# A change to a kernel

A Trainium2 kernel in raw Bass. Each change is traced through the code before it is run; then its result is given, and at the end why.

## The inputs

From the reference program:

~~~python
kernel_name = 'mk_vit_tower_d1_tok_img256_r4_2e78d6'
~~~

The reference program's inputs, by name, type and shape:

~~~text
x: float32 [4, 64, 64, 64]
L0_tok_qkv_w: float32 [192, 64]
L0_tok_qkv_b: float32 [192]
L0_tok_proj_w: float32 [64, 64]
L0_tok_proj_b: float32 [64]
L0_attn_norm_w: float32 [64]
L0_attn_in_proj_w: float32 [256, 64]
L0_attn_conv_w: float32 [128, 1, 4]
L0_attn_conv_b: float32 [128]
L0_attn_A_log: float32 [128, 16]
L0_attn_projB_w: float32 [16, 128]
L0_attn_projC_w: float32 [16, 128]
L0_attn_projDelta_w: float32 [128, 128]
L0_attn_projDelta_b: float32 [128]
L0_attn_D: float32 [128]
L0_attn_out_proj_w: float32 [64, 128]
L0_ffn_router_w1: float32 [64, 32]
L0_ffn_router_b1: float32 [32]
L0_ffn_router_w2: float32 [32, 6]
L0_ffn_router_b2: float32 [6]
L0_ffn_expert_w1: float32 [6, 64, 64]
L0_ffn_expert_b1: float32 [6, 64]
L0_ffn_expert_w2: float32 [6, 64, 64]
L0_ffn_expert_b2: float32 [6, 64]
L0_ffn_expert_w3: float32 [6, 64, 64]
L0_ffn_expert_b3: float32 [6, 64]
~~~

## The kernel

This version passes the check below. Parts that the changes do not touch are left out, as marked.

~~~python
from contextlib import ExitStack
import numpy as np
import concourse.bass as bass
from concourse import mybir
F32 = mybir.dt.float32
F32R = mybir.dt.float32r
BF16 = mybir.dt.bfloat16
ALU = mybir.AluOpType
ACT = mybir.ActivationFunctionType
X_AXIS = mybir.AxisListType.X
B, IMG, C = 4, 64, 64
HEADS, HD, WIN = 8, 8, 8
L = IMG * IMG
CH = 1024
NCH = B * L // CH
PER_IMAGE = L // CH
BAND = 512
NW = IMG // WIN
DI, NS, TAPS = 128, 16, 4
GD = 128 // NS
NU = DI // GD
E, EP, RH = 6, 3, 32
LN_EPS = 1e-5
RMS_EPS = 1.1920929e-07
SCALE = HD ** -0.5
ROOT = C ** -0.5
KEPT = [("ident", 128), ("wq", 128), ("wq2", 128), ("wk", 128), ("wk2", 128), ("wv", 128), ("bias_qk", 4),
# ... lines 28 to 32 left out
ONCE = [("bv_rep", 128), ("wp_row", 64), ("normw", 1), ("conv_in", 128), ("conv_tap", 256), ("z_in", 128),
        ("d_skip", 1), ("a_log", NU), ("rb1", 1), ("rw2", E)]
APART = [("eb3", NW * C)]
PACKED = KEPT + ONCE + APART
SELECT = [("unit_sel", 8 * 128), ("w_sel", EP * 128)]
def columns(plan):
    at, out = 0, {}
    for name, n in plan:
        out[name] = (at, at + n)
        at += n
    return out, at
COL, N_PACKED = columns(PACKED)
SEL, N_SELECT = columns(SELECT)
N_KEPT = sum(n for _, n in KEPT)
N_ONCE = sum(n for _, n in ONCE)
A_USES = [("xT", 0), ("k", 1), ("q", 0), ("k2", 1), ("q2", 0), ("v0", 0), ("v1", 1), ("S0", 0), ("S1", 0)]
for _w in range(NW):
    A_USES += [(f"P{_w}", 0)] + ([(f"S{_w + 2}", 0)] if _w + 2 < NW else [])
A_USES += [(f"T{_w}", 1) for _w in range(NW)] + [("oT", 0), ("proj", 1)]
B_USES = [(n, int(n == "z1")) for n in ("n0", "n1", "conv0", "conv1", "z0", "z1", "d0", "d1", "c0", "c1")]
PAIRED = (0, 3, 1, 4, 2, 5)
W_USES = [(f"wb_{_j}", 0) for _j in PAIRED]
G_USES = [(f"{_n}_{_e}", 0) for _e in range(EP) for _n in ("h1", "h2")]
F_USES = [(n, 0) for n in ("mo", "fT", "r", "lg", "h1_0", "h2_0", "h1_1", "h2_1", "h1_2", "h2_2", "wT", "outT", "out")]
LAYERS = ("h1_0", "h2_0", "h1_1", "h2_1", "h1_2", "h2_2")
LAYERS_PE = {15 + _i: _n for _i, _n in enumerate(LAYERS)}
LAYERS_ACT = {16 + _i: _n for _i, _n in enumerate(LAYERS)}
SLOTS = 2 * NU
AT = {"S": [9 + 2 * _w for _w in range(NW)], "max": [11 + 2 * _w for _w in range(NW)],
      "T": [12 + 2 * _w for _w in range(NW)], "P": [13 + 2 * _w for _w in range(NW)]}
class Signal:
    def __init__(self, sem, per):
        self.sem, self.per = sem, per
    def at(self, chunk, k):
        return max(chunk * self.per + k, 0)
class Use:
    def __init__(self, bank, filled, drained, index):
        self.bank, self.index = bank, index
        self.fills, self.drains = filled, drained
        self.filled, self.drained = filled.sem, drained.sem
    def opens(self, chunk):
        return self.drains.at(chunk, self.index)
    def full(self, chunk):
        return self.fills.at(chunk, self.index + 1)
    def empty(self, chunk):
        return self.drains.at(chunk, self.index + 1)
def tower(nc, x, packed, select, out):
    with ExitStack() as ctx:
        def sb(name, shape, dt=F32):
            return ctx.enter_context(nc.sbuf_tensor(name, shape, dt))
        def sem(name):
            return ctx.enter_context(nc.semaphore(name))
        def sig(name, per):
            return Signal(sem(name), per)
        psum = [ctx.enter_context(nc.psum_tensor(f"bank{i}", [128, 512], F32)) for i in range(8)]
        decay_ps, b_ps, y_ps = psum[0:2], psum[2], psum[3]
        def bank_uses(stage, uses, first):
            count = [sum(b == bank for _, b in uses) for bank in range(max(b for _, b in uses) + 1)]
            signals = [(Signal(sem(f"{stage}_filled{b}"), n), Signal(sem(f"{stage}_drained{b}"), n))
                       for b, n in enumerate(count)]
            return {name: Use(psum[first + b], *signals[b], [n for n, x in uses if x == b].index(name))
                    for name, b in uses}
        A = bank_uses("a", A_USES, 4)
        Bk = bank_uses("b", B_USES, 6)
        W = bank_uses("w", W_USES, 6)
        G = bank_uses("g", G_USES, 6)
        F = bank_uses("f", F_USES, 7)
        delta_dram = nc.dram_tensor("delta_rows", (NCH * DI, CH), F32).ap()
        xdel_dram = nc.dram_tensor("xdel_rows", (NCH * DI, CH), F32).ap()
# ... lines 102 to 107 left out
        d_col = sb("d_col", [128, 1])
        a_neg = sb("a_neg", [128, NU])
        h_bias = sb("h_bias", [128, C])
        rw2_2 = sb("rw2_2", [2 * RH, 2 * E])
# ... lines 112 to 123 left out
        att = sb("att", [128, NW, C])
        attT = xT
        hid = sb("hid", [128, NW, C])
        cen = sb("cen", [128, NW, C])
        sq = sb("sq", [128, NW, C])
        lnx = cen
        xn = sq
        h_ln = sb("h_ln", [128, 2, NW, C])
        st_a = sb("st_a", [128, 20, NW])
        xnT = sb("xnT", [128, 3 + CH])
        xz = sb("xz", [128, 2, 4, BAND])
        delta, ex_d, ln_d, xdel = (sb(n, [128, CH]) for n in ("delta", "ex_d", "ln_d", "xdel"))
        c_rep = sb("c_rep", [128, CH])
        dl = sb("dl", [128, 4, BAND])
        xd = sb("xd", [128, 8, BAND])
        hs = sb("hs", [128, 4, BAND])
        hc = sb("hc", [128, 8, BAND])
        state = sb("state", [128, NU])
        y_gated = sb("y_gated", [128, NW, 2, 64])
        h1 = sb("h1", [128, NW, C])
        fcen = sb("fcen", [128, NW, C])
        fsq = sb("fsq", [128, NW, C])
        fn = fsq
        st_f = sb("st_f", [128, 20, NW])
        rt = sb("rt", [128, 14, NW, E])
        w_parts = sb("w_parts", [128, NW, 2, E], F32R)
        fT = sb("fT", [128, 512])
        rh = sb("rh", [2 * RH, 512])
        wT = sb("wT", [4 * E, 512], F32R)
        eb3_2 = sb("eb3_2", [4 * E, 2, C])
        ew3_x = sb("ew3_x", [128, EP * C])
# ... lines 155 to 161 left out
        def col(name, a=0, b=None):
            lo, hi = COL[name]
            lo2, hi2 = lo + a, hi if b is None else lo + b
            if lo >= N_KEPT:
                return once[:, lo2 - N_KEPT:hi2 - N_KEPT]
            return wts[:, lo2:hi2]
        def rows(name, n, a=0, b=None):
            return col(name, a, b)[0:n]
        loaded, staged, placed, opened = sem("loaded"), sem("staged"), sem("placed"), sem("opened")
        setup_pe, setup_act, setup_dve, setup_pool = sem("setup_pe"), sem("setup_act"), sem("setup_dve"), sem("setup_pool")
# ... lines 172 to 176 left out
        rec_ready = sig("rec_ready", 1)
        att_ready = sig("att_ready", 1)
        ln1_dve = sig("ln1_dve", 2)
        ln1_act = sig("ln1_act", 7)
        ln1_pool = sig("ln1_pool", 15)
        tail_kept = sig("tail_kept", 1)
        silu_ready = sig("silu_ready", 1)
        soft_act = sig("soft_act", 2)
        soft_dve = sig("soft_dve", 1)
        soft_pool = sig("soft_pool", 8)
        kept = sig("kept", 32)
        dl_in = [sig(f"dl_in{i}", SLOTS // 4 * 16) for i in range(4)]
        xd_in = [sig(f"xd_in{i}", SLOTS // 8 * 16) for i in range(8)]
        b_full = sig("b_full", 2)
        decayed = sig("decayed", SLOTS)
        injected = sig("injected", SLOTS)
        scanned = sig("scanned", SLOTS)
        weighted = sig("weighted", SLOTS)
        stated = sig("stated", SLOTS // 2)
        y_quads = sig("y_quads", 8)
        gated = sig("gated", 2)
        skipped = sig("skipped", 2)
        ln2_dve = sig("ln2_dve", 2)
        ln2_act = sig("ln2_act", 4)
        ln2_pool = sig("ln2_pool", 7)
        route_dve = sig("route_dve", 12)
        route_pool = sig("route_pool", 13)
        route_act = sig("route_act", 2)
        stored = sig("stored", 16 * 16)
        def past(k):
            return k >= 0
        def group(n):
            u = n % NU
            return 4 * (u % 4) + u // 4
        def has(k):
            return 0 <= k < NCH
        def ahead(c, n, k):
            at = (c, n + k) if n + k < SLOTS else (c + 1, n + k - SLOTS)
            return at if has(at[0]) else None
        def attention_at(c, n):
            return (c + 3, n - 8) if n >= 8 else (c + 2, n + 24)
        def run(eng, body):
            for c in range(-3, NCH + 2):
                body(c, c % 2)
        block = ctx.enter_context(nc.Block())
        @block.sync
        def _(sp):
            def load(k):
                if past(k - 1):
                    sp.wait_ge(A["xT"].filled, A["xT"].full(k - 1))
                src = x[bass.ts(k, 2 * WIN), :, :].rearrange("(t i) j h -> (i j) t h", i=2)
                for half in range(2):
                    sp.dma_start(xin[:, half::2, :], src[:, 4 * half:4 * half + 4, :]).then_inc(x_in.sem, 16)
            def rows_of(dram, k, g, h):
                at = dram[bass.ds(k * DI + GD * g, GD), BAND * h:BAND * h + BAND]
                return at.unsqueeze(0).to_broadcast([NS, GD, BAND])
            def spread_delta(k, n):
                if n >= 4 or past(k - 1):
                    sp.wait_ge(decayed.sem, decayed.at(k, n - 3))
                sp.dma_start(dl[:, n % 4, :], rows_of(delta_dram, k, group(n), n // NU)).then_inc(dl_in[n % 4].sem, 16)
            def spread_xdel(k, n):
                if n == 0:
                    sp.wait_ge(kept.sem, kept.at(k, 32))
                elif n >= 8 or past(k - 1):
                    sp.wait_ge(scanned.sem, scanned.at(k, n - 7))
                sp.dma_start(xd[:, n % 8, :], rows_of(xdel_dram, k, group(n), n // NU)).then_inc(xd_in[n % 8].sem, 16)
            def heads(k, first, last):
                if first == 0:
                    sp.wait_ge(roped.sem, roped.at(k, 1))
                for i in range(first, last):
                    half, h = i % 2, HEADS // 2 + i // 2
                    p = slice(64 * half + HD * h, 64 * half + HD * h + HD)
                    sp.dma_start(k_heads[p, :, h, :], rot[p, 1, :].rearrange("p (w j) -> p w j", w=NW))\
                      .then_inc(heads_in.sem, 16)
            def queries(k):
                sp.wait_ge(roped.sem, roped.at(k, 2))
                for half in range(2):
                    p, other = slice(64 * half, 64 * half + 64), slice(64 - 64 * half, 128 - 64 * half)
                    sp.dma_start(q_diag[p, :, 64 * half:64 * half + 64],
                                 rot[other, 0, :].rearrange("p (w i) -> p w i", w=NW)).then_inc(heads_in.sem, 16)
            def keep(k, which):
                dram, src, done = ((delta_dram, delta, 6), (xdel_dram, xdel, 8))[which]
                sp.wait_ge(soft_pool.sem, soft_pool.at(k, done))
                sp.dma_start(dram[bass.ts(k, DI), :], src[:, :]).then_inc(kept.sem, 16)
            def store(k, first, last):
                if first == 0:
                    sp.wait_ge(F["out"].drained, F["out"].empty(k))
                for i in range(first, last):
                    par, r = i // WIN, i % WIN
                    dst = out[bass.ts(k * 2 + par, WIN), :, :].rearrange("i (w j) h -> i j w h", w=NW)
                    sp.dma_start(dst[r], res[8 * i:8 * i + 8, :, :]).then_inc(stored.sem, 16)
# ... lines 268 to 318 left out
                sp.dma_start(eb2_x[p, :], packed[other, lo:hi], allow_slow_non_contiguous=True).then_inc(placed, 16)
                lo, hi = COL["rw2"]
            run(sp, body)
            sp.wait_ge(stored.sem, stored.at(NCH - 1, 256))
        @block.tensor
        def _(pe):
            ident = col("ident")
            def turn(to, src, unit, waits):
                if waits:
                    return pe.matmul(to, src, unit, start=True, stop=True)
                return pe.transpose(to, src, unit)
            def spread_b(k, q, h):
                if h == 0:
                    pe.wait_ge(silu_ready.sem, silu_ready.at(k, 1))
                if h or past(k - 1):
                    pe.wait_ge(injected.sem, injected.at(k, NU * h))
                pe.matmul(b_ps[:, :], col("wb"), xz[:, q, h, :], start=True, stop=True).then_inc(b_full.sem, 1)
            def collect(k, q, quad):
                h, i = quad // 4, quad % 4
                if i == 0:
                    pe.wait_ge(skipped.sem, skipped.at(k, h + 1))
                for g in range(4):
                    n = 4 * quad + g
                    pe.wait_ge(weighted.sem, weighted.at(k, n + 1))
                    last = pe.matmul(y_ps[32 * g:32 * g + 32, :], col("y_sel", 32 * i, 32 * i + 32), hc[:, n % 8, :],
                                     start=False, stop=True, skip_group_check=True)
                last.then_inc(y_quads.sem, 1)
            def fill(use, k):
                if use.index or past(k - 1):
                    pe.wait_ge(use.drained, use.opens(k))
            def keys_queries(k, names, weights):
                uses = [A[name] for name in names]
                for use in uses:
                    fill(use, k)
                if names[0] == "k":
                    pe.wait_ge(A["xT"].drained, A["xT"].empty(k))
                for crossed, use in enumerate(uses):
                    for half in range(2):
                        p, to = slice(64 * half, 64 * half + 64), 64 * (half ^ crossed)
                        last = pe.matmul(use.bank[to:to + 64, :], col(weights[crossed], 64 * half, 64 * half + 64)[p], xT[p, :],
                                         start=True, stop=True)
                    last.then_inc(use.filled, 1)
            def attend_first(k, s):
                if s == 1:
                    keys_queries(k, ("k", "q"), ("wk", "wq"))
                if s == 3:
                    keys_queries(k, ("k2", "q2"), ("wk2", "wq2"))
                if s in AT["T"]:
                    turned(k, AT["T"].index(s))
                if s in AT["P"]:
                    values(k, AT["P"].index(s))
            def attend(k, s):
                if s == 0:
                    use = A["xT"]
                    fill(use, k)
                    pe.wait_ge(x_in.sem, x_in.at(k, 32))
                    for i in range(4):
                        last = turn(use.bank[:, 128 * i:128 * i + 128], xin[:, 2 * i:2 * i + 2, :], ident, i == 0)
                    last.then_inc(use.filled, 1)
                for v in range(2):
                    if s == 5 + v:
                        use = A[f"v{v}"]
                        fill(use, k)
                        for i in range(4):
                            w = 4 * v + i
                            for half in range(2):
                                last = pe.matmul(use.bank[64 * half:64 * half + 64, 64 * i:64 * i + 64],
                                                 xT[:, 64 * w:64 * w + 64], col("wv", 64 * half, 64 * half + 64),
                                                 start=True, stop=True)
                        last.then_inc(use.filled, 1)
                if s in AT["S"]:
                    scores(k, AT["S"].index(s))
                if s == 30:
                    use = A["oT"]
                    fill(use, k)
                    pe.wait_ge(att_ready.sem, att_ready.at(k, 1))
                    for i in range(4):
                        last = pe.transpose(use.bank[:, 128 * i:128 * i + 128], att[:, 2 * i:2 * i + 2, :], ident)
                    last.then_inc(use.filled, 1)
                if s == 31:
                    use = A["proj"]
                    fill(use, k)
                    pe.wait_ge(A["oT"].drained, A["oT"].empty(k))
                    for i in range(4):
                        last = pe.matmul(use.bank[:, 128 * i:128 * i + 128], attT[:, 128 * i:128 * i + 128], col("wp"),
                                         start=True, stop=True)
                    last.then_inc(use.filled, 1)
            def scores(k, w):
                use = A[f"S{w}"]
                fill(use, k)
                if w == 0:
                    pe.wait_ge(heads_in.sem, heads_in.at(k, 160))
                    pe.wait_ge(heads_act.sem, heads_act.at(k, HEADS // 2))
                pe.matmul(use.bank[:, :], q_diag[:, w, :], k_heads[:, w, :, :], start=True, stop=True)\
                  .then_inc(use.filled, 1)
            def turned(k, w):
                use = A[f"T{w}"]
                fill(use, k)
                pe.wait_ge(shift_ready.sem, shift_ready.at(k, w + 1))
                for hp in range(4):
                    at = slice(128 * hp, 128 * hp + 128)
                    pe.matmul(use.bank[:, at], k_heads[:, w, 2 * hp:2 * hp + 2, :], q_diag[:, w, :], start=True, stop=True)
                    last = pe.matmul(use.bank[:, at], shift[:, w % 2, 2 * hp:2 * hp + 2, :], ident_b[:, :],
                                     start=False, stop=True, skip_group_check=True)
                last.then_inc(use.filled, 1)
# ... lines 424 to 469 left out
            def from_x(k, q, name, wt, h):
                use = Bk[name]
                fill(use, k)
                pe.matmul(use.bank[:, :], col(wt), xz[:, q, h, :], start=True, stop=True).then_inc(use.filled, 1)
            def second(k, q, n):
                if n == 0:
                    if past(k - 2):
                        pe.wait_ge(W["wb_5"].drained, W["wb_5"].empty(k - 2))
                    from_x(k, q, "c1", "wc", 1)
            def experts(k, n):
                if n == 4:
                    use = F["mo"]
                    fill(use, k)
                    pe.wait_ge(gated.sem, gated.at(k, 2))
                    for w in range(NW):
                        last = pe.matmul(use.bank[:, C * w:C * w + C], y_gated[:, w, :, :], col("w_out"),
                                         start=True, stop=True)
                    last.then_inc(use.filled, 1)
                if n == 12:
                    use = F["fT"]
                    fill(use, k)
                    if has(k + 2):
                        pe.wait_ge(Bk["z1"].drained, Bk["z1"].empty(k + 2))
                    pe.wait_ge(ln2_pool.sem, ln2_pool.at(k, 7))
                    for i in range(4):
                        last = pe.transpose(use.bank[:, 128 * i:128 * i + 128], fn[:, 2 * i:2 * i + 2, :], ident)
                    last.then_inc(use.filled, 1)
                if n == 13:
                    use = F["r"]
                    fill(use, k)
                    pe.matmul(use.bank[0:2 * RH, :], col("rw1"), fT[:, :], start=True, stop=True).then_inc(use.filled, 1)
                if n == 14:
                    use = F["lg"]
                    fill(use, k)
                    for i in range(4):
                        last = pe.matmul(use.bank[:, 2 * E * i:2 * E * i + 2 * E], rh[:, 128 * i:128 * i + 128],
                                         rw2_2[:, :], start=True, stop=True)
                    last.then_inc(use.filled, 1)
                if n == 23:
                    use = F["wT"]
                    fill(use, k)
                    pe.wait_ge(route_pool.sem, route_pool.at(k, 13))
                    for i in range(4):
                        last = pe.transpose(use.bank[0:4 * E, 128 * i:128 * i + 128],
                                            w_parts[:, 2 * i:2 * i + 2, :, :].bitcast(F32), ident)
                    last.then_inc(use.filled, 1)
                if n == 26:
                    use = F["outT"]
                    fill(use, k)
                    for s in range(2):
                        pe.matmul(use.bank[64 * s:64 * s + 64, :], eb3_2[:, s, :], wT[:, :].bitcast(F32),
                                  start=True, stop=True)
                for e, slot in enumerate((27, 29, 31)):
                    if n == slot:
                        layer3(k, e)
                if n == SLOTS + 2:
                    use = F["out"]
                    fill(use, k)
                    for i in range(4):
                        last = pe.transpose(use.bank[:, 128 * i:128 * i + 128], outT[:, 128 * i:128 * i + 128], ident)
                    last.then_inc(use.filled, 1)
            def weights(k, n, before, chunk):
                if 24 <= n < 24 + 2 * EP:
                    j = PAIRED[n - 24]
                    use = W[f"wb_{j}"]
                    fill(use, k)
                    if n == 24:
                        pe.wait_ge(before.drained, before.empty(chunk))
                        pe.wait_ge(F["wT"].drained, F["wT"].empty(k))
                    pe.matmul(use.bank[:, :], w_sel[:, j, :], wT[:, :], start=True, stop=True)\
                      .then_inc(use.filled, 1)
            def layers(k, n, before):
                name = LAYERS_PE.get(n)
                if name:
                    what, e = name.split("_")
                    if what == "h1":
                        layer1(k, int(e), before)
                    else:
                        layer2(k, int(e))
            def layer1(k, e, before):
                uses = F[f"h1_{e}"], G[f"h1_{e}"]
                for use in uses:
                    fill(use, k)
                if e == 0 and before:
                    pe.wait_ge(before[0].drained, before[0].empty(before[1]))
                for s, use in enumerate(uses):
                    p, at = slice(64 * s, 64 * s + 64), 128 * (EP * s + e)
                    pe.matmul(use.bank[:, :], col("ew1", at, at + 128)[p], fT[p, :], start=True, stop=True)\
                      .then_inc(use.filled, 1)
            def layer2(k, e):
                uses = F[f"h2_{e}"], G[f"h2_{e}"]
                for use in uses:
                    fill(use, k)
                for s, use in enumerate(uses):
                    for par in range(2):
                        p, to, at = slice(64 * par, 64 * par + 64), 64 * (par ^ s), 128 * e + 64 * par
                        last = pe.matmul(use.bank[to:to + 64, :], col("ew2", at, at + 64)[p], e1[p, s, :],
                                         start=True, stop=True)
                    last.then_inc(use.filled, 1)
            def layer3(k, e):
                use = F["outT"]
                pe.wait_ge(W[f"wb_{e + EP}"].drained, W[f"wb_{e + EP}"].empty(k))
                for s in range(2):
                    w3 = ew3_x[:, C * e:C * e + C] if s else col("ew3", C * e, C * e + C)
                    last = pe.matmul(use.bank[64 * s:64 * s + 64, :], w3, ew[:, EP * s + e, :],
                                     start=False, stop=True, skip_group_check=True)
                if e == EP - 1:
                    last.then_inc(use.filled, 1)
# ... lines 578 to 606 left out
            pe.wait_ge(loaded, 32)
            pe.matmul(y_ps[:, :], ident, wts[:, 0:BAND], start=True, stop=True).then_inc(opened, 1)
            pe.matmul(b_ps[:, 0:C], rows("bv_rep", 65), rows("wp_row", 65), start=True, stop=True)\
              .then_inc(setup_pe, 1)
# ... lines 611 to 616 left out
        def _(act):
            def tables(name):
                act.preload_act_table_set(name)
            def copy(out_, in_):
                return act.activation(out_, in_, ACT.Copy)
            def decay(k, n):
                g = group(n)
                act.wait_ge(dl_in[n % 4].sem, dl_in[n % 4].at(k, 16 * (n // 4) + 16))
                if n > 1 or past(k - 1):
                    act.wait_ge(scanned.sem, scanned.at(k, n - 1))
                act.activation(decay_ps[n % 2][:, :], dl[:, n % 4, :], ACT.Exp, scale=a_neg[:, g:g + 1])\
                   .then_inc(decayed.sem, 1)
            def values_out(k, s):
# ... lines 630 to 634 left out
                if s in AT["P"]:
# ... lines 636 to 638 left out
                    if w == 0 and past(k - 1):
                        act.wait_ge(att_ready.sem, att_ready.at(k - 1, 1))
                    copy(pv[:, w, :, :], use.bank[:, 0:72].rearrange("p (h c) -> p h c", h=HEADS)).then_inc(use.drained, 1)
            def attend(k, s):
                if s == 0:
                    use = A["xT"]
                    act.wait_ge(use.filled, use.full(k))
                    copy(xT[:, :].rearrange("p (w i j) -> p w i j", w=NW, i=WIN),
                         use.bank[:, :].rearrange("p (i w j) -> p w i j", w=NW, i=WIN)).then_inc(use.drained, 1)
                for v in range(2):
                    if s == 5 + v:
                        use = A[f"v{v}"]
                        act.wait_ge(use.filled, use.full(k))
                        for half in range(2):
                            p = slice(64 * half, 64 * half + 64)
                            last = copy(v_diag[p, 4 * v:4 * v + 4, :, 9 * half:9 * half + 8],
                                        use.bank[p, 0:256].rearrange("p (w g c) -> p w g c", w=4, g=8))
                        last.then_inc(use.drained, 1)
                if s == 30:
                    use = A["oT"]
                    act.wait_ge(use.filled, use.full(k))
                    copy(attT[:, :], use.bank[:, :]).then_inc(use.drained, 1)
            def inv_root(k, st, v, which, half, to, mine, first):
                act.activation(st[:, to, :], st[:, v, :], ACT.Ln, bias=eps[:, which:which + 1]).then_inc(mine.sem, 1)
                act.activation(st[:, half, :], st[:, v, :], ACT.Identity, bias=eps[:, which + 2:which + 3], scale=-0.5)\
                   .then_inc(mine.sem, 1)
                act.wait_ge(mine.sem, mine.at(k, first))
                act.activation(st[:, to + 1, :], st[:, to, :], ACT.Exp, scale=-0.5).then_inc(mine.sem, 1)
            def normalize(k, n):
                if n == 11:
                    act.wait_ge(ln1_pool.sem, ln1_pool.at(k, 2))
                    act.activation(sq[:, :, :], cen[:, :, :], ACT.Square, scale=ROOT).then_inc(ln1_act.sem, 1)
                if n == 15:
                    act.wait_ge(ln1_dve.sem, ln1_dve.at(k, 2))
                    inv_root(k, st_a, 2, 0, 3, 4, ln1_act, 2)
                if n == 24:
                    act.wait_ge(ln1_pool.sem, ln1_pool.at(k, 8))
                    inv_root(k, st_a, 14, 1, 11, 12, ln1_act, 5)
            def prepare(k, q, n):
# ... lines 678 to 696 left out
                for h in range(2):
# ... lines 698 to 704 left out
                    if n == 6 + h:
                        use = Bk[f"z{h}"]
                        act.wait_ge(use.filled, use.full(k))
                        copy(xz[:, q, 2 + h, :], use.bank[:, :]).then_inc(use.drained, 1)
                if n == 8:
                    tables("silu_and_others")
# ... lines 711 to 713 left out
                for h in range(2):
                    if n == 10 + h:
                        use = Bk[f"d{h}"]
                        at = slice(BAND * h, BAND * h + BAND)
                        act.wait_ge(use.filled, use.full(k))
                        if h == 0 and past(k - 1):
                            act.wait_ge(soft_pool.sem, soft_pool.at(k - 1, 8))
                            act.wait_ge(kept.sem, kept.at(k - 1, 32))
                        act.activation(delta[:, at], use.bank[:, :], ACT.Relu, bias=col("delta_b"))
                        act.activation(ex_d[:, at], use.bank[:, :], ACT.Abs, bias=col("delta_b")).then_inc(use.drained, 1)
                if n == 12:
                    act.wait_ge(Bk["d1"].drained, Bk["d1"].empty(k))
                    act.activation(ex_d[:, :], ex_d[:, :], ACT.Exp, scale=-1.0).then_inc(soft_act.sem, 1)
                    act.wait_ge(soft_act.sem, soft_act.at(k, 1))
                    act.activation(ln_d[:, :], ex_d[:, :], ACT.Ln, bias=1.0).then_inc(soft_act.sem, 1)
                if n == 22:
                    rep(k, "c0", 0)
            def second(k, q, n):
                if n == 1:
                    rep(k, "c1", 1)
                if n in (4, 20):
                    skip(k, q, n // 20)
            def skip(k, q, h):
                if h or past(k - 1):
                    act.wait_ge(gated.sem, gated.at(k, h))
                else:
                    act.wait_ge(opened, 1)
                act.activation(y_ps[:, :], xz[:, q, h, :], ACT.Identity, scale=d_col[:, :]).then_inc(skipped.sem, 1)
            def rep(k, name, h):
                use = Bk[name]
                act.wait_ge(use.filled, use.full(k))
                if past(k - 1):
                    act.wait_ge(weighted.sem, weighted.at(k - 1, NU * h + NU))
                copy(c_rep[:, BAND * h:BAND * h + BAND], use.bank[:, :]).then_inc(use.drained, 1)
            def experts(k, n):
                if n == 7:
                    act.wait_ge(ln2_pool.sem, ln2_pool.at(k, 2))
                    act.activation(fsq[:, :, :], fcen[:, :, :], ACT.Square, scale=ROOT).then_inc(ln2_act.sem, 1)
                if n == 9:
                    act.wait_ge(ln2_dve.sem, ln2_dve.at(k, 2))
                    inv_root(k, st_f, 2, 0, 3, 4, ln2_act, 2)
                if n == 12:
                    use = F["fT"]
                    act.wait_ge(use.filled, use.full(k))
                    copy(fT[:, :], use.bank[:, :]).then_inc(use.drained, 1)
                if n == 13:
                    use = F["r"]
                    act.wait_ge(use.filled, use.full(k))
                    act.activation(rh[:, :], use.bank[0:2 * RH, :], ACT.Relu, bias=rb1_2[:, :]).then_inc(use.drained, 1)
                if n == 16:
                    act.wait_ge(route_pool.sem, route_pool.at(k, 1))
                    act.activation(rt[:, 2, :, :], rt[:, 1, :, :], ACT.Exp).then_inc(route_act.sem, 1)
                if n == 21:
                    act.wait_ge(route_pool.sem, route_pool.at(k, 6))
                    act.activation(st_f[:, 14, :], st_f[:, 13, :], ACT.Exp).then_inc(route_act.sem, 1)
                if n == 23:
                    use = F["wT"]
                    act.wait_ge(use.filled, use.full(k))
                    copy(wT[:, :], use.bank[0:4 * E, :]).then_inc(use.drained, 1)
                if n == SLOTS + 1:
                    use = F["outT"]
                    act.wait_ge(use.filled, use.full(k))
                    copy(outT[:, :], use.bank[:, :]).then_inc(use.drained, 1)
            def layers(k, n):
                name = LAYERS_ACT.get(n)
# ... lines 779 to 789 left out
            def heads(k, s):
                if s in (5, 6):
                    for h in (2 * s - 10, 2 * s - 9):
                        if h == 0:
                            act.wait_ge(roped.sem, roped.at(k, 1))
                        act.activation(k_heads[:, :, h, :], rot[:, 1, :].rearrange("p (w j) -> p w j", w=NW), ACT.Copy,
                                       scale=col("headmask", h, h + 1)).then_inc(heads_act.sem, 1)
            def shift_out(k, s):
                if s in AT["max"]:
                    w = AT["max"].index(s)
                    act.wait_ge(A[f"S{w}"].drained, A[f"S{w}"].empty(k))
                    copy(shift[:, w % 2, :, :], neg_max[:, w % 2, :].unsqueeze(2).to_broadcast([128, HEADS, 64]))\
                        .then_inc(shift_ready.sem, 1)
            def body(c, odd):
                for n in range(SLOTS):
# ... lines 805 to 817 left out
                    if has(c - 2):
                        experts(c - 2, SLOTS + n)
                    if has(k):
                        attend(k, s)
# ... lines 822 to 824 left out
                    if has(c + 2):
                        normalize(c + 2, n)
            act.wait_ge(loaded, 32)
            act.activation(a_neg[:, :], col("a_log"), ACT.Exp).then_inc(setup_act, 1)
            act.wait_ge(setup_act, 1)
            act.activation(a_neg[:, :], a_neg[:, :], ACT.Copy, scale=-1.0).then_inc(setup_act, 1)
            act.wait_ge(setup_act, 2)
            tables("natural_log_exp_and_others")
            act.wait_ge(placed, 192)
            act.wait_ge(setup_pool, 15)
            act.wait_ge(setup_dve, 11)
            run(act, body)
        @block.vector
        def _(dve):
            def feed(k, n):
                h = n // NU
                dve.wait_ge(xd_in[n % 8].sem, xd_in[n % 8].at(k, 16 * (n // 8) + 16))
                if n % NU == 0:
                    dve.wait_ge(b_full.sem, b_full.at(k, h + 1))
                dve.tensor_tensor(xd[:, n % 8, :], xd[:, n % 8, :], b_ps[:, :], ALU.mult).then_inc(injected.sem, 1)
            def scan(k, n):
                u = n % NU
                dve.wait_ge(injected.sem, injected.at(k, n + 1))
                dve.wait_ge(decayed.sem, decayed.at(k, n + 1))
                if n > 3 or past(k - 1):
                    dve.wait_ge(weighted.sem, weighted.at(k, n - 3))
                    dve.wait_ge(stated.sem, stated.at(k, n // 2 - 1))
                dve.tensor_tensor_scan(hs[:, n % 4, :], decay_ps[n % 2][:, :], xd[:, n % 8, :],
                                       state[:, u:u + 1], ALU.mult, ALU.add).then_inc(scanned.sem, 1)
            def gated_out(k, q, h):
                order = "p (i w j) -> p w i j"
                dve.wait_ge(y_quads.sem, y_quads.at(k, 4 * h + 4))
                if h == 0 and past(k - 1):
                    dve.wait_ge(F["mo"].filled, F["mo"].full(k - 1))
                dve.tensor_tensor(y_gated[:, :, h, :].rearrange("p w (i j) -> p w i j", i=8),
                                  y_ps[:, :].rearrange(order, i=8, w=8),
                                  xz[:, q, 2 + h, :].rearrange(order, i=8, w=8), ALU.mult)\
                   .then_inc(gated.sem, 1)
            def maxima(k, s):
                if s in AT["max"]:
                    w = AT["max"].index(s)
                    use = A[f"S{w}"]
                    dve.wait_ge(use.filled, use.full(k))
                    dve.tensor_reduce(neg_max[:, w % 2, :], use.bank[:, :].rearrange("p (h j) -> p h j", h=HEADS),
                                      X_AXIS, ALU.max, negate=True).then_inc(use.drained, 1)
            def attend(k, s):
                for at, i, name, tab, b in ((2, 1, "k", "cos", 2), (2, 0, "q", "cos", 0), (3, 3, "k2", "sin", 3), (3, 2, "q2", "sin", 1)):
                    if s == at:
                        use = A[name]
                        dve.wait_ge(use.filled, use.full(k))
                        if name == "k" and past(k - 1):
                            dve.wait_ge(heads_in.sem, heads_in.at(k - 1, 160))
                            dve.wait_ge(heads_act.sem, heads_act.at(k - 1, HEADS // 2))
                        dve.scalar_tensor_tensor(
                            out=rot[:, i, :].rearrange("p (w i) -> p w i", w=NW),
                            in0=use.bank[:, :].rearrange("p (w i) -> p w i", w=NW), scalar=col("bias_qk", b, b + 1),
                            in1=col(tab).unsqueeze(1).to_broadcast([128, NW, 64]),
                            op0=ALU.add, op1=ALU.mult).then_inc(use.drained, 1)
                if s == 29:
                    dve.wait_ge(A["P7"].drained, A["P7"].empty(k))
                    if past(k - 1):
                        dve.wait_ge(att_ready.sem, att_ready.at(k - 1, 1))
                    dve.reciprocal(rec[:, :, :].unsqueeze(3), pv[:, :, :, HD:HD + 1]).then_inc(rec_ready.sem, 1)
# ... lines 888 to 903 left out
            def prepare(k, n):
                if n == 13:
                    dve.wait_ge(soft_act.sem, soft_act.at(k, 1))
                    if past(k - 1):
                        dve.wait_ge(kept.sem, kept.at(k - 1, 32))
                    dve.tensor_scalar(xdel[:, :], ex_d[:, :], 1.0, -1.0, ALU.add, ALU.add).then_inc(soft_dve.sem, 1)
            def experts(k, q, n):
                st, done = st_f, ln2_dve
                if n == 5:
                    use = F["mo"]
                    dve.wait_ge(use.filled, use.full(k))
                    dve.wait_ge(ln1_pool.sem, ln1_pool.at(k, 15))
                    dve.tensor_tensor(h1[:, :, :], use.bank[:, :].rearrange("p (w h) -> p w h", w=NW), h_ln[:, q, :, :], ALU.add)\
                       .then_inc(use.drained, 1)
                    dve.wait_ge(F["mo"].drained, F["mo"].empty(k))
                    dve.tensor_reduce(st[:, 0, :], h1[:, :, :], X_AXIS, ALU.add).then_inc(done.sem, 1)
                if n == 8:
                    dve.wait_ge(ln2_act.sem, ln2_act.at(k, 1))
                    dve.tensor_reduce(st[:, 2, :], fsq[:, :, :], X_AXIS, ALU.add).then_inc(done.sem, 1)
                if 15 <= n < 23:
                    route(k, n)
                if 25 <= n < 25 + 2 * EP:
                    j = PAIRED[n - 25]
                    use = W[f"wb_{j}"]
                    dve.wait_ge(use.filled, use.full(k))
                    dve.tensor_tensor(ew[:, j, :], ew[:, j, :], use.bank[:, :], ALU.mult).then_inc(use.drained, 1)
                if n == SLOTS + 3:
                    use = F["out"]
                    dve.wait_ge(use.filled, use.full(k))
                    if past(k - 1):
                        dve.wait_ge(stored.sem, stored.at(k - 1, 256))
                    dve.tensor_tensor(res[:, :, :], use.bank[:, :].rearrange("p (w h) -> p w h", w=NW), h1[:, :, :],
                                      ALU.add).then_inc(use.drained, 1)
            def route(k, n):
                st, done = st_f, route_dve
                def over(src, to, op):
                    dve.tensor_reduce(st[:, to, :], rt[:, src, :, :], X_AXIS, op).then_inc(done.sem, 1)
# ... lines 941 to 997 left out
            dve.tensor_copy(d_col[:, :], col("d_skip")).then_inc(setup_dve, 1)
            dve.tensor_scalar(conv_w[:, 0, :], col("conv_in"), col("normw"), None, ALU.mult).then_inc(setup_dve, 1)
            dve.tensor_scalar(z_w[:, :], col("z_in"), col("normw"), None, ALU.mult).then_inc(setup_dve, 1)
            dve.wait_ge(setup_dve, 7)
            dve.tensor_tensor(conv_w[:, 1, :], conv_w[:, 0, :], col("conv_tap", 128, 256), ALU.mult)\
# ... lines 1003 to 1006 left out
            dve.wait_ge(setup_pe, 1)
            dve.tensor_copy(h_bias[:, :], b_ps[:, 0:C]).then_inc(setup_dve, 1)
            dve.wait_ge(setup_dve, 11)
            dve.wait_ge(setup_pool, 15)
            run(dve, body)
        @block.gpsimd
        def _(pool):
            def const(i):
                return eps[:, i:i + 1].to_broadcast([128, NW])
            def center(k, src, st, dst, done):
                pool.tensor_tensor(st[:, 1, :], st[:, 0, :], const(4), ALU.mult).then_inc(done.sem, 1)
                pool.wait_ge(done.sem, done.at(k, 1))
                pool.tensor_tensor(dst[:, :, :], src[:, :, :], st[:, 1, :].unsqueeze(2).to_broadcast([128, NW, C]),
                                   ALU.subtract).then_inc(done.sem, 1)
            def refine(k, st, w, r0, tmp, dst, done, first):
                pool.tensor_tensor(st[:, tmp, :], st[:, r0, :], st[:, r0, :], ALU.mult).then_inc(done.sem, 1)
                pool.wait_ge(done.sem, done.at(k, first + 1))
                pool.tensor_tensor(st[:, tmp + 1, :], st[:, tmp, :], st[:, w, :], ALU.mult).then_inc(done.sem, 1)
                pool.wait_ge(done.sem, done.at(k, first + 2))
                pool.tensor_tensor(st[:, tmp, :], st[:, tmp + 1, :], const(5), ALU.add).then_inc(done.sem, 1)
                pool.wait_ge(done.sem, done.at(k, first + 3))
                pool.tensor_tensor(st[:, dst, :], st[:, tmp, :], st[:, r0, :], ALU.mult).then_inc(done.sem, 1)
                pool.wait_ge(done.sem, done.at(k, first + 4))
            def scale(k, src, r, dst, done):
                pool.tensor_tensor(dst[:, :, :], src[:, :, :], r.unsqueeze(2).to_broadcast([128, NW, C]),
                                   ALU.mult).then_inc(done.sem, 1)
            def weigh(k, n):
                h = n // NU
                pool.wait_ge(scanned.sem, scanned.at(k, n + 1))
                if n % NU == 0:
                    pool.wait_ge(Bk[f"c{h}"].drained, Bk[f"c{h}"].empty(k))
                if n >= 8 or past(k - 1):
                    pool.wait_ge(y_quads.sem, y_quads.at(k, n // 4 - 1))
                pool.tensor_tensor(hc[:, n % 8, :], hs[:, n % 4, :], c_rep[:, BAND * h:BAND * h + BAND], ALU.mult)\
                    .then_inc(weighted.sem, 1)
                if n % 2:
                    u, last = n % NU, hs[:, n % 4 - 1:n % 4 + 1, BAND - 1]
                    if h == 0:
                        pool.tensor_copy(state[:, u - 1:u + 1], last).then_inc(stated.sem, 1)
                    else:
                        pool.tensor_tensor(state[:, u - 1:u + 1], last,
                                           col("keep", k + 1, k + 2).to_broadcast([128, 2]), ALU.mult)\
                            .then_inc(stated.sem, 1)
            def attend(k, s):
                for at, i, names in ((4, 1, ("k", "k2")), (4, 0, ("q", "q2"))):
                    if s == at:
                        for name in names:
                            pool.wait_ge(A[name].drained, A[name].empty(k))
                        pool.tensor_tensor(rot[:, i, :], rot[:, i, :], rot[:, 2 + i, :], ALU.add).then_inc(roped.sem, 1)
                if s == 29:
                    pool.wait_ge(rec_ready.sem, rec_ready.at(k, 1))
                    pool.tensor_tensor(att[:, :, :].rearrange("p w (h c) -> p w h c", h=HEADS), pv[:, :, :, 0:HD],
                                       rec[:, :, :].unsqueeze(3).to_broadcast([128, NW, HEADS, HD]), ALU.mult)\
                        .then_inc(att_ready.sem, 1)
            def normalize(k, n):
                if n == 10:
                    pool.wait_ge(ln1_dve.sem, ln1_dve.at(k, 1))
                    center(k, hid, st_a, cen, ln1_pool)
                if n == 23:
                    pool.wait_ge(ln1_act.sem, ln1_act.at(k, 4))
                    refine(k, st_a, 3, 5, 7, 6, ln1_pool, 2)
                    pool.tensor_tensor(st_a[:, 9, :], st_a[:, 2, :], st_a[:, 6, :], ALU.mult).then_inc(ln1_pool.sem, 1)
                    pool.wait_ge(ln1_pool.sem, ln1_pool.at(k, 7))
                    pool.tensor_tensor(st_a[:, 14, :], st_a[:, 9, :], st_a[:, 6, :], ALU.mult).then_inc(ln1_pool.sem, 1)
                    scale(k, cen, st_a[:, 6, :], lnx, ln1_pool)
                if n == 25:
# ... lines 1073 to 1075 left out
            def prepare(k, q, n):
                if n == 6:
                    if past(k - 2):
                        pool.wait_ge(F["mo"].drained, F["mo"].empty(k - 2))
                    pool.tensor_tensor(h_ln[:, q, :, :], hid[:, :, :], lnx[:, :, :], ALU.add).then_inc(ln1_pool.sem, 1)
# ... lines 1081 to 1096 left out
            def experts(k, n):
                if n == 6:
                    pool.wait_ge(ln2_dve.sem, ln2_dve.at(k, 1))
                    center(k, h1, st_f, fcen, ln2_pool)
                if n == 11:
                    pool.wait_ge(ln2_act.sem, ln2_act.at(k, 4))
                    refine(k, st_f, 3, 5, 7, 6, ln2_pool, 2)
                    scale(k, fcen, st_f[:, 6, :], fn, ln2_pool)
                route(k, n)
            def route(k, n):
                st, done = st_f, route_pool
                wide = [128, NW, E]
                def wide_of(slot):
                    return st[:, slot, :].unsqueeze(2).to_broadcast(wide)
                def step(to, a, b, op):
                    pool.tensor_tensor(to, a, b, op).then_inc(done.sem, 1)
                def after(k_done):
                    pool.wait_ge(done.sem, done.at(k, k_done))
                def row(i):
                    return rt[:, i, :, :]
# ... lines 1117 to 1123 left out
                if n == 18:
                    pool.wait_ge(route_dve.sem, route_dve.at(k, 5))
                    step(row(5), row(4), rev, ALU.mult)
                if n == 19:
                    pool.wait_ge(route_dve.sem, route_dve.at(k, 7))
                    step(row(11), row(6), eps[:, 6:7].unsqueeze(2).to_broadcast(wide), ALU.mult)
                    after(4)
                    step(row(7), row(11), row(3), ALU.add)
                if n == 20:
                    pool.wait_ge(route_dve.sem, route_dve.at(k, 9))
                    step(st[:, 13, :], st[:, 17, :], st[:, 16, :], ALU.subtract)
                    step(row(9), row(8), rev, ALU.mult)
                if n == 21:
                    pool.wait_ge(route_act.sem, route_act.at(k, 2))
                    step(st[:, 15, :], st[:, 14, :], const(7), ALU.add)
                if n == 22:
                    pool.wait_ge(route_dve.sem, route_dve.at(k, 11))
                    step(row(11), row(10), wide_of(14), ALU.mult)
                    after(9)
                    step(row(12), row(11), row(6), ALU.add)
                    after(10)
                    pool.wait_ge(route_dve.sem, route_dve.at(k, 12))
                    step(row(13), row(12), wide_of(18), ALU.mult)
                    after(11)
                    step(w_parts[:, :, 0, :], row(13), eps[:, 7:8].unsqueeze(2).to_broadcast(wide), ALU.mult)
                    after(12)
                    step(w_parts[:, :, 1, :], row(13), w_parts[:, :, 0, :].bitcast(F32), ALU.subtract)
            def body(c, odd):
                for n in range(SLOTS):
                    k, s = attention_at(c, n)
                    if has(c):
                        weigh(c, n)
                    if has(c - 1):
                        experts(c - 1, n)
                    if has(k):
                        attend(k, s)
                    if has(c + 2):
                        normalize(c + 2, n)
                    if has(c + 1):
                        prepare(c + 1, 1 - odd, n)
            pool.memset(staging[0:4 * E, :], 0.0).then_inc(setup_pool, 1)
            pool.memset(q_diag[:, :, :], 0.0).then_inc(setup_pool, 1)
            pool.memset(v_diag[:, :, :, :], 0.0).then_inc(setup_pool, 1)
            pool.memset(k_heads[:, :, :, :], 0.0).then_inc(setup_pool, 1)
            for half in range(2):
                pool.wait_ge(setup_pool, 3 + half)
                pool.memset(v_diag[64 * half:64 * half + 64, :, :, 9 * half + 8:9 * half + 9], 1.0)\
                    .then_inc(setup_pool, 1)
# ... lines 1172 to 1178 left out
def pack(v):
    w = np.zeros((128, N_PACKED), np.float32)
    s = np.zeros((128, N_SELECT), np.float32)
    def put(name, a, row=0, at=0):
        lo = COL[name][0] + at
        w[row:row + a.shape[0], lo:lo + a.shape[1]] = a
# ... lines 1185 to 1191 left out
        at = 64 * half
# ... lines 1193 to 1201 left out
    for ch in range(128):
        c = ch % HD
        ang = pos * freq[(c % 4) // 2]
        ang = np.repeat(ang, WIN) if c < 4 else np.tile(ang, WIN)
# ... lines 1206 to 1258 left out
def kernel(**inputs):
    import concourse.bacc as bacc
    from concourse.bass_utils import run_bass_kernel_spmd
    v = {name: np.ascontiguousarray(a) for name, a in inputs.items()}
    packed, select = pack(v)
    arrays = {"x": v["x"].reshape(B * IMG, IMG, C), "packed": packed, "select": select}
    nc = bacc.Bacc("TRN2", target_bir_lowering=False, num_devices=1)
    args = [nc.dram_tensor(f"in_{n}_dram", a.shape, F32, kind="ExternalInput").ap() for n, a in arrays.items()]
    out = nc.dram_tensor("out_dram", (B * IMG, IMG, C), F32, kind="ExternalOutput").ap()
    tower(nc, *args, out)
    r = run_bass_kernel_spmd(nc, [{f"in_{n}_dram": a for n, a in arrays.items()}], core_ids=[0])
    return r.results[0]["out_dram"].reshape(B, L, C)
~~~

## The check

Each version is built for the chip and then run in the instruction-level simulator with its race detector on. The run must end, and the outputs must be finite and agree with the reference within bounds. A version can fail by a data race, a semaphore race, a deadlock, NaN or inf, wrong values, a read of memory that it has not written, or a refusal by the build. The simulator fills memory that was never written with NaN and refuses most reads of bytes that still belong to an earlier tile.

## Change 1, to the kernel above

~~~diff
--- before.py
+++ after.py
@@ -60,6 +60,7 @@
 SLOTS = 2 * NU
 AT = {"S": [9 + 2 * _w for _w in range(NW)], "max": [11 + 2 * _w for _w in range(NW)],
       "T": [12 + 2 * _w for _w in range(NW)], "P": [13 + 2 * _w for _w in range(NW)]}
+POOL_UNITS = (24, 26, 28, 30)
 class Signal:
     def __init__(self, sem, per):
         self.sem, self.per = sem, per
@@ -136,6 +137,7 @@
         c_rep = sb("c_rep", [128, CH])
         dl = sb("dl", [128, 4, BAND])
         xd = sb("xd", [128, 8, BAND])
+        b_sb = sb("b_sb", [128, BAND])
         hs = sb("hs", [128, 4, BAND])
         hc = sb("hc", [128, 8, BAND])
         state = sb("state", [128, NU])
@@ -189,7 +191,9 @@
         xd_in = [sig(f"xd_in{i}", SLOTS // 8 * 16) for i in range(8)]
         b_full = sig("b_full", 2)
         decayed = sig("decayed", SLOTS)
-        injected = sig("injected", SLOTS)
+        injected = sig("injected", SLOTS - len(POOL_UNITS))
+        pool_injected = sig("pool_injected", len(POOL_UNITS))
+        b_copied = sig("b_copied", 1)
         scanned = sig("scanned", SLOTS)
         weighted = sig("weighted", SLOTS)
         stated = sig("stated", SLOTS // 2)
@@ -210,6 +214,8 @@
             return 4 * (u % 4) + u // 4
         def has(k):
             return 0 <= k < NCH
+        def by_dve(n):
+            return n - sum(u < n for u in POOL_UNITS)
         def ahead(c, n, k):
             at = (c, n + k) if n + k < SLOTS else (c + 1, n + k - SLOTS)
             return at if has(at[0]) else None
@@ -331,7 +337,9 @@
                 if h == 0:
                     pe.wait_ge(silu_ready.sem, silu_ready.at(k, 1))
                 if h or past(k - 1):
-                    pe.wait_ge(injected.sem, injected.at(k, NU * h))
+                    pe.wait_ge(injected.sem, injected.at(k, by_dve(NU * h)))
+                if h == 0 and past(k - 1):
+                    pe.wait_ge(b_copied.sem, b_copied.at(k - 1, 1))
                 pe.matmul(b_ps[:, :], col("wb"), xz[:, q, h, :], start=True, stop=True).then_inc(b_full.sem, 1)
             def collect(k, q, quad):
                 h, i = quad // 4, quad % 4
@@ -733,6 +741,11 @@
                     rep(k, "c1", 1)
                 if n in (4, 20):
                     skip(k, q, n // 20)
+                if n == 17:
+                    act.wait_ge(b_full.sem, b_full.at(k, 2))
+                    if past(k - 1):
+                        act.wait_ge(pool_injected.sem, pool_injected.at(k - 1, len(POOL_UNITS)))
+                    copy(b_sb[:, :], b_ps[:, :]).then_inc(b_copied.sem, 1)
             def skip(k, q, h):
                 if h or past(k - 1):
                     act.wait_ge(gated.sem, gated.at(k, h))
@@ -837,6 +850,8 @@
         @block.vector
         def _(dve):
             def feed(k, n):
+                if n in POOL_UNITS:
+                    return
                 h = n // NU
                 dve.wait_ge(xd_in[n % 8].sem, xd_in[n % 8].at(k, 16 * (n // 8) + 16))
                 if n % NU == 0:
@@ -844,7 +859,10 @@
                 dve.tensor_tensor(xd[:, n % 8, :], xd[:, n % 8, :], b_ps[:, :], ALU.mult).then_inc(injected.sem, 1)
             def scan(k, n):
                 u = n % NU
-                dve.wait_ge(injected.sem, injected.at(k, n + 1))
+                if n in POOL_UNITS:
+                    dve.wait_ge(pool_injected.sem, pool_injected.at(k, POOL_UNITS.index(n) + 1))
+                else:
+                    dve.wait_ge(injected.sem, injected.at(k, by_dve(n + 1)))
                 dve.wait_ge(decayed.sem, decayed.at(k, n + 1))
                 if n > 3 or past(k - 1):
                     dve.wait_ge(weighted.sem, weighted.at(k, n - 3))
@@ -1047,6 +1065,11 @@
                         pool.tensor_tensor(state[:, u - 1:u + 1], last,
                                            col("keep", k + 1, k + 2).to_broadcast([128, 2]), ALU.mult)\
                             .then_inc(stated.sem, 1)
+            def feed(k, n):
+                if n == POOL_UNITS[0]:
+                    pool.wait_ge(b_copied.sem, b_copied.at(k, 1))
+                pool.wait_ge(xd_in[n % 8].sem, xd_in[n % 8].at(k, 16 * (n // 8) + 16))
+                pool.tensor_tensor(xd[:, n % 8, :], xd[:, n % 8, :], b_sb[:, :], ALU.mult).then_inc(pool_injected.sem, 1)
             def attend(k, s):
                 for at, i, names in ((4, 1, ("k", "k2")), (4, 0, ("q", "q2"))):
                     if s == at:
@@ -1153,6 +1176,8 @@
                     k, s = attention_at(c, n)
                     if has(c):
                         weigh(c, n)
+                        if n + 3 in POOL_UNITS:
+                            feed(c, n + 3)
                     if has(c - 1):
                         experts(c - 1, n)
                     if has(k):
~~~

### Trace

1. The hunks, in order.
- `POOL_UNITS = (24, 26, 28, 30)` names four scan units.
- `b_sb` is a new SBUF tensor, [128, 512] fp32, 2048 bytes per partition.
- `injected` drops from 32 to 28 per chunk. `pool_injected` (4 per chunk) and `b_copied` (1 per chunk) are new semaphores.
- `by_dve(n)` counts the units below n that stay on VectorE.
- `spread_b` on TensorE uses `by_dve(NU * h)` and adds a wait on `b_copied` before overwriting `b_ps` (bank 2).
- ScalarE `second` at n == 17 copies `b_ps` into `b_sb`.
- VectorE `feed` returns early for the four units, and `scan` chooses its semaphore.
- GpSimd gains `feed`, called after `weigh(c, n)` when `n + 3 in POOL_UNITS`, that is at n = 21, 23, 25, 27.

2. Do the counts still agree? NU is 16 and SLOTS is 32. `by_dve(0)` = 0 and `by_dve(16)` = 16. Unit 0 waits for `by_dve(1)` = 1, and unit 23 for 24. Unit 25 waits for `by_dve(26)` = 25, and the VectorE feeds up to 25 are 0..23 and 25, also 25. Unit 27 waits for 26, 29 for 27 and 31 for `by_dve(32)` = 28, the new `per`. Units 24, 26, 28 and 30 wait for `pool_injected` 1, 2, 3 and 4. In chunk 1 unit 0 waits for 29. Every count matches.

3. Can one wait be met by different increments? `injected` is raised only by VectorE, `pool_injected` only by GpSimd and `b_copied` only by ScalarE, each in its own queue's order and with one increment per instruction. All are monotonic and none is cleared. No semaphore race follows.

4. Is `b_sb` written before its first read? The read in GpSimd `feed` at n = 24 follows `pool.wait_ge(b_copied.sem, b_copied.at(k, 1))`; feeds 26, 28 and 30 sit behind it in the same queue. The next chunk's copy waits for `pool_injected.at(k - 1, 4)`, so all four reads have completed before `b_sb` is rewritten. Chunk 0 has no earlier reader. The copy covers 512 columns and waits for `b_full.at(k, 2)`, so the half-1 B values are in `b_ps`; units 24 to 30 all have h = 1. The right half is used.

5. Is `b_ps` overwritten while ScalarE reads it? For h = 1, the copy of the same chunk has not started, because it needs `b_full` 2. For h = 0 of chunk k, `pe.wait_ge(b_copied.sem, b_copied.at(k - 1, 1))` holds the matmul until the copy is done, and `injected.at(k, 0)` = 28k holds it until all VectorE feeds of chunk k−1 have finished. Writes against both readers are ordered.

6. What about `xd` slots? Units 24, 26, 28 and 30 use slots 0, 2, 4 and 6. GpSimd waits for `xd_in[0]` at 16·3+16 = 64 of the chunk, which is the fourth DMA into that slot. The refill of a slot waits on `scanned` for n ≥ 8, or for n ≥ 1 past chunk 0; scan of unit 24 itself waits on `pool_injected`, so a refill behind the scan is behind the multiply. For (k, 0) the printed wait is only `kept`, and the order of SP's calls is left out; any ordering through `scanned` still carries the GpSimd multiply, since the scan waits for it. Nothing is lost here.

7. Are the GpSimd operands legal? `xd` and `b_sb` are both SBUF, same shape [128, 512] fp32, output in place. GpSimd never names `b_ps`, which the Trainium skill's PSUM page would forbid. The multiply reads no partition that another Pool core wrote in the previous instruction: `weigh` writes `hc` and possibly `state`. Legal.

8. Can the engines wait in a ring? GpSimd `feed(24)` comes after `weigh(c, 21)`, which needs scan 21. Scan 24 needs that feed and follows scan 21. At the last trip `feed(30)` follows `weigh(27)`, and scan 30 follows scan 27. `xd` unit 30 needs `scanned.at(k, 23)`, scan 22. All point backwards.
ScalarE at n = 17 needs `b_full` 2, which needs `injected` 16, feeds 0..15; feed 15 needs its DMA, which needs scan 7. VectorE itself needs half 1 in `b_ps` before scan 16. The wait on `pool_injected` concerns the previous chunk. Exact places in the left-out bodies cannot be read, but no printed line makes a ring.

9. Does the 2048-byte growth fit? Several tensors are declared in left-out lines, so the total cannot be formed. It stays an open risk, not a finding.

10. Who else touches bank 2 while ScalarE copies it? Previously `b_ps` was read by VectorE alone. VectorE `feed` executes `dve.tensor_tensor(xd[:, n % 8, :], xd[:, n % 8, :], b_ps[:, :], ALU.mult)` for units 16..23, 25, 27, 29 and 31 of half 1. The new `copy(b_sb[:, :], b_ps[:, :])` waits for `b_full` 2, and feed 16 waits for exactly the same event. Question: does anything separate copy and feeds? The copy has no wait on `injected`, and VectorE `feed` has no wait on `b_copied`. The only other candidate is the path through scans: scan 24 waits for `pool_injected`, and so for `b_copied`, but feeds 16 to 23 precede scan 24 and feel nothing of it.

11. Is that overlap harmful? Both accesses are reads of all 128 partitions and 512 columns, so no value is changed by order. The Trainium skill's PSUM page, however, says that ScalarE and VectorE reading one bank and quadrant at once raise a collision, reads against reads included, and that readers then mostly get wrong data. The copy and VectorE feeds 16 to 23 therefore form an unordered pair on bank 2.

12. Do other printed bank uses share readers like this? Each `Use` has one draining engine, and `fill` makes the next use of the same stage and bank wait for that drain; where stages share a bank, separate waits on `drained` hand it over. `y_ps` is handed on through `skipped`, `y_quads` and `gated`; `decay_ps` through `decayed` and `scanned`. The copy is the only printed pair of concurrent readers of a bank.

13. Weighing. Counts, `b_sb` ordering, `xd` reuse and overwrite of `b_ps` all close. Two doubts remain: the space total, which cannot be formed, and the unordered ScalarE and VectorE reads of bank 2, which no printed line closes. The latter recurs in every chunk and is expected to be met first, as a PSUM bank conflict. If the detector only counts pairs with a write, the version would be expected to pass, so the forecast stays moderate.

Verdict before the run: it fails with a data race (chance of passing: 47 in 100).

### Result

The version failed with a data race.

~~~text
PsumBankConflict: PSUM bank conflict (core 0): Activation READ(bank2) and the earlier DVE READ(bank2) both use PSUM bank 2, partitions 0-31, and nothing orders them: the earlier instruction is DVE instruction #103 and engine Activation is only synchronized with DVE instructions through #102.
Prior Instruction I-14076 : DVE TensorTensor wait:S[xd_in3]>=48 out=[dt.float32@xd_set+1536:[[4096, 128], [1, 512]]] in=[dt.float32@xd_set+1536:[[4096, 128], [1, 512]], dt.float32@bank2_set:[[512, 128], [1, 512]]] op=AluOpType.mult  update:S[injected]++1
Current Instruction I-9940 : ACT Activation wait:S[b_full]>=2 out=[dt.float32@b_sb_set:[[512, 128], [1, 512]]] in=[dt.float32@bank2_set:[[512, 128], [1, 512]], 0, 1, 0] func=ActivationFunctionType.Copy  update:S[b_copied]++1
~~~

## Trying a fix

Steps 10 and 11 found it. The Activation READ is `copy(b_sb[:, :], b_ps[:, :])`; DVE #103, waiting for `xd_in3` at 48, is feed 19 of chunk 0, beyond Activation's #102. Copying on VectorE before feed 16 puts all bank 2 readers in one queue.

~~~diff
--- before.py
+++ after.py
@@ -742,9 +742,4 @@
                 if n in (4, 20):
                     skip(k, q, n // 20)
-                if n == 17:
-                    act.wait_ge(b_full.sem, b_full.at(k, 2))
-                    if past(k - 1):
-                        act.wait_ge(pool_injected.sem, pool_injected.at(k - 1, len(POOL_UNITS)))
-                    copy(b_sb[:, :], b_ps[:, :]).then_inc(b_copied.sem, 1)
             def skip(k, q, h):
                 if h or past(k - 1):
@@ -857,4 +852,8 @@
                 if n % NU == 0:
                     dve.wait_ge(b_full.sem, b_full.at(k, h + 1))
+                if n == NU:
+                    if past(k - 1):
+                        dve.wait_ge(pool_injected.sem, pool_injected.at(k - 1, len(POOL_UNITS)))
+                    dve.tensor_copy(b_sb[:, :], b_ps[:, :]).then_inc(b_copied.sem, 1)
                 dve.tensor_tensor(xd[:, n % 8, :], xd[:, n % 8, :], b_ps[:, :], ALU.mult).then_inc(injected.sem, 1)
             def scan(k, n):
~~~

VectorE alone now reads `b_ps` during the scan, and `b_full` 2 precedes its copy. The wait for `pool_injected` of the previous chunk protects `b_sb`; scan 30 there already needed that count, so no ring appears. `b_copied` still rises once per chunk, and TensorE's overwrite still waits for it. The first conflict may have hidden a fault in GpSimd's `xd` reuse or in left-out call order, but the scans appear to carry those orders. Chance of passing: 88 in 100.

The patched version passed the check.

The pass confirms that one queue for the readers of `b_ps` removes the conflict; the patched version was not run on a chip. The patch cures the fault. It gives up the ScalarE copy: VectorE takes one copy per chunk, while the four multiplies stay on GpSimd. TensorE's kept `b_copied` wait likely repeats what `injected` already orders. A ScalarE copy with waits both ways was another place, not tried.

## Why change 1 failed

The rule comes from the message and from the Trainium skill's PSUM page: two engines on one bank and quadrant collide, reads against reads included. Before the change only VectorE read `b_ps`, and during the scan `b_full` and `injected` ordered it against TensorE's writes. By that page a chip would be harmed when the reads overlap in time, with an error and mostly wrong data.

The trace in hindsight. Step 10 decided it, with step 11 supplying the rule that two reads collide.

False in step 10: "The only other candidate is the path through scans: scan 24". ScalarE's `decay` also waits on `scanned`, and each scan waits for its unit's injection, so ScalarE can already be ordered after some feeds.

False in step 11: "VectorE feeds 16 to 23 therefore form an unordered pair". The message orders ScalarE after everything through #102, so in the reported case the range starts at 19.

Step 8's lack of a ring rested partly on the left-out `body`; the patched version ran to its end, with the copy moved. The first result settles step 13's doubt over read pairs. The build got through, so step 9's space doubt is closed too.

To carry over. When an engine is given a new access to a PSUM bank, check that waits order it, directly or through a chain, against every access to that bank and quadrant by another engine, reads against reads included.
